# A change to a kernel

A Trainium2 kernel in Tile for eight cores. Each change is traced through the code before it is run; then its result is given, and at the end why.

## The inputs

From the reference program:

~~~python
kernel_name = 'mk_xattn_ffn_d2_seqx_r8_6b52ad'
~~~

The reference program's inputs, by name, type and shape, before any split over the cores:

~~~text
x: bfloat16 [8, 128, 512]
ctx_4096: bfloat16 [8, 128, 512]
L0_xattn_Wt: bfloat16 [128, 128]
L0_xattn_Wp: bfloat16 [128, 128]
L0_xattn_Wg: bfloat16 [128, 128]
L0_xattn_Wz: bfloat16 [128, 16]
L0_xattn_gn_w: bfloat16 [128]
L0_xattn_gn_b: bfloat16 [128]
L0_ffn_weight_q: bfloat16 [512, 512]
L0_ffn_fp8_scales: bfloat16 [2048]
L0_ffn_bias: bfloat16 [512]
L1_xattn_Wq: bfloat16 [1536, 512]
L1_xattn_Wk: bfloat16 [384, 512]
L1_xattn_Wv: bfloat16 [384, 512]
L1_xattn_Wo: bfloat16 [512, 1536]
L1_ffn_kernel: bfloat16 [512, 512]
L1_ffn_bias: bfloat16 [512]
~~~

## The kernel

This version passes the check below.

~~~python
import math
from contextlib import ExitStack
import concourse.bass as bass
import concourse.tile as tile
from concourse import mybir
BF = mybir.dt.bfloat16
F16 = mybir.dt.float16
F32 = mybir.dt.float32
ALU = mybir.AluOpType
ACT = mybir.ActivationFunctionType
AX = mybir.AxisListType
ET = mybir.EngineType
MAGIC = 12582912.0
HB = 1536.0
def input_shard_spec():
    m = ("core_a", "core_b", "hbm")
    return {
        "x": (m, None, None),
        "ctx_4096": (m, None, None),
        "L1_xattn_Wq": (m, None),
        "L1_xattn_Wo": (m, None),
        "L1_ffn_kernel": (None, m),
    }
def kernel(tc, ins, outs):
    nc = tc.nc
    V, A, G, T, S = nc.vector, nc.scalar, nc.gpsimd, nc.tensor, nc.sync
    out = outs[0]
    es = ExitStack()
    with (
        tc.sbuf_pool(name="w", bufs=1) as wp,
        tc.sbuf_pool(name="wk", bufs=2) as sp,
        tc.psum_pool(name="pt", bufs=3) as ptp,
        tc.psum_pool(name="pm", bufs=2) as pmp,
        tc.psum_pool(name="pw", bufs=1) as pwp,
        tc.psum_pool(name="ps", bufs=2) as psp,
        tc.manual_schedule(engines={ET.PE, ET.DVE, ET.Activation, ET.Pool, ET.SP}),
    ):
        def sb(shape, dt, name):
            return wp.tile(shape, dt, name=name)
        def col(name, n=1):
            return wp.tile([128, n], F32, name=name)
        cs = sb([128, 512], BF, "cs")
        xs = sb([128, 512], BF, "xs")
        w0 = {n: sb([128, 128], BF, "n" + n) for n in ("Wp", "Wg", "Wt")}
        wz = sb([128, 16], BF, "wz")
        gnw = sb([128, 1], BF, "gnw")
        gnb = sb([128, 1], BF, "gnb")
        wqn = sb([128, 4, 512], BF, "wqn")
        fsc = sb([128, 4, 4], BF, "fsc")
        b0 = sb([128, 512], BF, "b0")
        b1 = sb([128, 512], BF, "b1")
        wkn = sb([128, 3, 512], BF, "wkn")
        wvn = sb([128, 3, 512], BF, "wvn")
        wqs = sb([96, 2, 512], BF, "wqs")
        wos = sb([64, 1536], BF, "wos")
        kns = sb([128, 4, 64], BF, "kns")
        wqt = sb([128, 4, 2, 96], BF, "wqt")
        wot = sb([128, 12 * 64 + 12], BF, "wot")
        kdt = sb([128, 4, 64], BF, "kdt")
        wqT = sb([128, 8, 4 * 2 * 96], BF, "wqT")
        woT = sb([128, 8, 12 * 64 + 12], BF, "woT")
        kd = sb([128, 8, 4 * 64], BF, "kd")
        evs = [sb([128, 8, 256], BF, f"every{i}") for i in range(2)]
        cc = es.enter_context(tc.collective(replica_groups=[list(range(8))],
                                            shared_outs=[wqT[:], woT[:], kd[:], evs[0][:], evs[1][:]], sems=5))
        S.dma_start(out=cs[:], in_=ins["ctx_4096"][0])
        A.dma_start(out=w0["Wg"][:], in_=ins["L0_xattn_Wg"][:, :])
        S.dma_start(out=xs[:], in_=ins["x"][0])
        A.dma_start(out=wz[:], in_=ins["L0_xattn_Wz"][:, :])
        S.dma_start(out=wqs[:], in_=ins["L1_xattn_Wq"][:, :].rearrange("(b p) k -> p b k", p=96))
        S.dma_start(out=w0["Wp"][:], in_=ins["L0_xattn_Wp"][:, :])
        A.dma_start(out=w0["Wt"][:], in_=ins["L0_xattn_Wt"][:, :])
        A.dma_start(out=fsc[:], in_=ins["L0_ffn_fp8_scales"][:].rearrange("(b p k) -> p b k", p=128, k=4))
        A.dma_start(out=gnw[:], in_=ins["L0_xattn_gn_w"][:].rearrange("(p o) -> p o", o=1))
        nc.scalar.preload_act_table_set("natural_log_exp_and_others")
        S.dma_start(out=wqn[:], in_=ins["L0_ffn_weight_q"][:, :].rearrange("(b p) k -> p b k", p=128))
        S.dma_start(out=wos[:], in_=ins["L1_xattn_Wo"][:, :])
        S.dma_start(out=wkn[:], in_=ins["L1_xattn_Wk"][:, :].rearrange("(b p) k -> p b k", p=128))
        S.dma_start(out=wvn[:], in_=ins["L1_xattn_Wv"][:, :].rearrange("(b p) k -> p b k", p=128))
        wzb = sb([128, 8, 16], BF, "wzb")
        idf = sb([128, 128], F32, "idf")
        gm = sb([128, 8, 16], F32, "gm")
        idb = sb([128, 128], BF, "idb")
        idh = sb([128, 128], F16, "idh")
        wrm = sb([128, 512], BF, "wrm")
        o512 = sb([128, 1], BF, "o512")
        eps = col("eps")
        hb = col("hb")
        vv = sb([128, 2, 4, 97], BF, "vv")
        V.memset(wrm[:], 1.0)
        V.memset(eps[:], 1e-5)
        V.memset(o512[:], 1.0 / 512.0)
        V.memset(hb[:], MAGIC)
        V.memset(vv[:, :, :, 96:97], 1.0)
        G.memset(idf[:], 0.0)
        G.affine_select(out=idf[:], in_=idf[:], compare_op=ALU.not_equal, fill=1.0, base=0,
                        pattern=[[-1, 128]], channel_multiplier=1)
        G.memset(gm[:], 1.0 / 16.0)
        G.affine_select(out=gm[:], in_=gm[:], compare_op=ALU.is_ge, fill=0.0, base=0,
                        pattern=[[-16, 8], [0, 16]], channel_multiplier=1)
        G.affine_select(out=gm[:], in_=gm[:], compare_op=ALU.is_ge, fill=0.0, base=15,
                        pattern=[[16, 8], [0, 16]], channel_multiplier=-1)
        G.tensor_tensor(wzb[:], gm[:], wz[:].unsqueeze(1).to_broadcast([128, 8, 16]), ALU.mult)
        G.dma_start(out=gnb[:], in_=ins["L0_xattn_gn_b"][:].rearrange("(p o) -> p o", o=1))
        G.dma_start(out=kns[:], in_=ins["L1_ffn_kernel"][:, :].rearrange("(b p) f -> p b f", p=128))
        G.dma_start(out=b0[:], in_=ins["L0_ffn_bias"][:].rearrange("(o n) -> o n", o=1).to_broadcast([128, 512]))
        G.dma_start(out=b1[:], in_=ins["L1_ffn_bias"][:].rearrange("(o n) -> o n", o=1).to_broadcast([128, 512]))
        V.tensor_copy(idb[:], idf[:])
        V.tensor_copy(idh[:], idf[:])
        gmf = gm[:].rearrange("p a b -> p (a b)")
        def flat(t):
            return t[:].rearrange("p a b -> p (a b)")
        dm = pwp.tile([128, 512], F32, name="pw")
        def warm(n, t=None):
            for _ in range(n):
                T.matmul((t or dm)[:], lhsT=wrm[:, :128], rhs=wrm[:], start=True, stop=True)
        def tr(srcs, dt=BF):
            p = ptp.tile([128, 1024], dt, name="ptp")
            for i, s in enumerate(srcs):
                T.transpose(p[:, i * 128:(i + 1) * 128], s, (idb if dt is BF else idh)[:])
            return p
        nsc = -1.0 / math.sqrt(96.0)
        def bcast(dst, src, j):
            return cc.remote_dma_broadcast_einops(dst[:], src, remote_sem=cc.sems[j], repeat="R p f -> S p R f")
        junk = sb([128, 512], BF, "junk")
        sc_j = sb([128, 512], BF, "scj")
        warm(4)
        cst = col("cst", 6)
        cmv = col("cmv", 2)
        st = col("xst", 6)
        mv = col("xmv", 2)
        csc = sb([128, 512], BF, "csc")
        cmb = sb([128, 1], BF, "cmb")
        wgT = sb([128, 128], BF, "wgT")
        wzT = sb([128, 128], BF, "wzT")
        uT = sb([128, 128], BF, "uT")
        wpT = sb([128, 128], BF, "wpT")
        gsb = sb([128, 512], F32, "gsb")
        xh = sb([128, 512], BF, "xh")
        lx = col("lx")
        rx = col("rx")
        p = tr([w0["Wg"][:]])
        V.bn_stats(cst[:], cs[:])
        V.bn_aggr(cmv[:], cst[:])
        V.tensor_copy(wgT[:], p[:, :128])
        V.bn_stats(st[:], xs[:])
        V.tensor_scalar(csc[:], cs[:], cmv[:, 0:1], None, ALU.subtract)
        V.bn_aggr(mv[:], st[:])
        V.tensor_copy(cmb[:], cmv[:, 0:1])
        A.activation(lx[:], mv[:, 1:2], ACT.Ln, bias=eps[:])
        A.activation(rx[:], lx[:], ACT.Exp, scale=-0.5)
        pgg = pmp.tile([128, 512], F32, name="pm")
        T.matmul(pgg[:], lhsT=wgT[:], rhs=cs[:], start=True, stop=True)
        pz_ = tr([flat(wzb)])
        V.tensor_copy(wzT[:], pz_[:, :128])
        p = tr([w0["Wp"][:]])
        V.tensor_copy(wpT[:], p[:, :128])
        pz = psp.tile([128, 128], F32, name="ps")
        T.matmul(pz[:], lhsT=w0["Wt"][:], rhs=wzT[:], start=True, stop=True)
        A.copy(uT[:], pz[:])
        V.tensor_scalar(xh[:], xs[:], mv[:, 0:1], rx[:], ALU.subtract, ALU.mult)
        A.copy(gsb[:], pgg[:])
        pwq = ptp.tile([128, 4, 2, 96], BF, name="ptp")
        def q_tr(d):
            for b in range(2):
                T.transpose(pwq[:, d, b, :], wqs[:, b, d * 128:(d + 1) * 128], idb[:96, :96])
        q_tr(0)
        q_tr(1)
        pu = psp.tile([128, 512], F32, name="ps")
        T.matmul(pu[:], lhsT=uT[:], rhs=csc[:], start=True, stop=True)
        pp = pmp.tile([128, 512], F32, name="pm")
        T.matmul(pp[:], lhsT=wpT[:], rhs=xh[:], start=True, stop=True)
        pub = pmp.tile([128, 1], F32, name="pm")
        T.matmul(pub[:], lhsT=uT[:], rhs=cmb[:], start=True, stop=True)
        umv = col("umv", 4)
        A.activation(sc_j[:], pu[:], ACT.Square, accum_out=umv[:, 2:3])
        arow = col("arow")
        V.scalar_tensor_tensor(junk[:], pp[:], 1.0, gsb[:], ALU.mult, ALU.mult, accum_out=arow[:])
        V.tensor_copy(umv[:, 0:1], pub[:])
        V.tensor_scalar(umv[:, 3:4], umv[:, 0:1], umv[:, 0:1], None, ALU.mult)
        V.scalar_tensor_tensor(umv[:, 1:2], umv[:, 2:3], 1.0 / 512, umv[:, 3:4], ALU.mult, ALU.add)
        wd = sb([128, 4, 4, 128], BF, "wd")
        fs32 = col("fs32", 4)
        V.tensor_copy(fs32[:], fsc[:, 2, :])
        def wd_block(b, eng, k0=0, k1=4):
            eng.tensor_tensor(wd[:, b, k0:k1], wqn[:, b, k0 * 128:k1 * 128].rearrange("p (k c) -> p k c", k=k1 - k0),
                              fsc[:, b, k0:k1].unsqueeze(2).to_broadcast([128, k1 - k0, 128]), ALU.mult)
        wd_block(0, G)
        wd_block(1, G)
        for k in range(3):
            A.activation(wd[:, 2, k, :], wqn[:, 2, k * 128:(k + 1) * 128], ACT.Copy, scale=fs32[:, k:k + 1])
        q_tr(2)
        q_tr(3)
        warm(1)
        cT = sb([128, 4, 128], BF, "cT")
        pa_ = pmp.tile([128, 1], F32, name="pm")
        T.matmul(pa_[:], lhsT=gmf, rhs=arow[:], start=True, stop=True)
        pg = psp.tile([128, 2], F32, name="ps")
        T.matmul(pg[:], lhsT=gmf, rhs=umv[:, 0:2], start=True, stop=True)
        pc = tr([cs[:, i * 128:(i + 1) * 128] for i in range(4)])
        warm(1)
        gs = col("gs", 4)
        at = col("at", 6)
        wd_block(3, V)
        A.activation(at[:, 0:1], pa_[:], ACT.Square, scale=256.0)
        A.activation(gs[:, 2:3], pg[:, 0:1], ACT.Square)
        V.tensor_scalar(gs[:, 3:4], pg[:, 1:2], gs[:, 2:3], 0.0, ALU.subtract, ALU.max)
        A.activation(at[:, 1:2], at[:, 0:1], ACT.Ln, scale=gs[:, 3:4], bias=eps[:])
        A.activation(at[:, 2:3], at[:, 1:2], ACT.Exp, scale=-0.5)
        wd_block(2, V, 3, 4)
        al = col("al")
        base = sb([128, 512], F32, "base")
        V.scalar_tensor_tensor(base[:], xs[:], mv[:, 0:1], csc[:], ALU.subtract, ALU.add)
        gnw32 = col("gnw32")
        V.tensor_scalar(gnw32[:], gnw[:], 256.0, None, ALU.mult)
        V.scalar_tensor_tensor(al[:], pa_[:], at[:, 2:3], gnw32[:], ALU.mult, ALU.mult)
        x1b = sb([128, 512], BF, "x1b")
        V.scalar_tensor_tensor(x1b[:], pu[:], al[:], base[:], ALU.mult, ALU.add)
        base2 = sb([128, 512], F32, "base2")
        G.tensor_tensor(base2[:], base[:], b0[:], ALU.add)
        A.activation(wqt[:].rearrange("p a b c -> p (a b c)"), pwq[:].rearrange("p a b c -> p (a b c)"), ACT.Copy, scale=nsc)
        inc_q = bcast(wqT, wqt[:].rearrange("p a b c -> p (a b c)"), 0)
        A.copy(flat(cT), pc[:, :512])
        wkT = sb([128, 4, 384], BF, "wkT")
        wvT = sb([128, 4, 384], BF, "wvT")
        kT = sb([96, 4, 256], BF, "kT")
        kvs = [(dst, src[:, b, d * 128:(d + 1) * 128]) for dst, src in ((wkT, wkn), (wvT, wvn))
               for d in range(4) for b in range(3)]
        def kv_tr(j):
            return tr([s for _, s in kvs[j * 8:j * 8 + 8]])
        def kv_ev(j, p):
            if j == 0:
                A.copy(flat(wkT)[:, 0:1024], p[:])
            elif j == 1:
                V.tensor_copy(flat(wkT)[:, 1024:1536], p[:, :512])
                A.copy(flat(wvT)[:, 0:512], p[:, 512:])
            else:
                A.copy(flat(wvT)[:, 512:1536], p[:])
        def k_mm(xT, j, hs, eng=None):
            pk = pmp.tile([96, 4, 128], F32, name="pm") if j else psp.tile([96, 4, 128], F32, name="ps")
            for i, h in enumerate(hs):
                for d in range(4):
                    T.matmul(pk[:, i, :], lhsT=wkT[:, d, h * 96:(h + 1) * 96], rhs=xT[:, d, :],
                             start=d == 0, stop=d == 3)
            (V.tensor_copy if eng is V else A.copy)(kT[:, hs[0]:hs[-1] + 1, j * 128:(j + 1) * 128], pk[:, :len(hs), :])
        pvs = []
        def vv_ev(eng=V):
            pv, j = pvs.pop()
            (A.copy if eng is A else V.tensor_copy)(vv[:, j, :, 0:96], pv[:])
        def vv_mm(xT, j, eng, ev=True):
            pv = pmp.tile([128, 4, 96], F32, name="pm") if j else psp.tile([128, 4, 96], F32, name="ps")
            for d in range(4):
                T.matmul(pv[:].rearrange("p a b -> p (a b)"), lhsT=xT[:, d, :], rhs=wvT[:, d, :], start=d == 0, stop=d == 3)
            pvs.append((pv, j))
            if ev:
                vv_ev(eng)
        wdT = sb([128, 4, 512], BF, "wdT")
        pwd = [ptp.tile([128, 2, 4, 128], BF, name="ptp") for _ in range(2)]
        for bs_ in ((0, 2, 3), (1,)):
            for k2 in range(2):
                for b in bs_:
                    for k in range(2):
                        T.transpose(pwd[k2][:, k, b, :], wd[:, b, k2 * 2 + k, :], idb[:])
        A.copy(wdT[:, 0:2, :].rearrange("p a b -> p (a b)"), pwd[0][:].rearrange("p a b c -> p (a b c)"))
        V.tensor_copy(wdT[:, 2:4, :].rearrange("p a b -> p (a b)"), pwd[1][:].rearrange("p a b c -> p (a b c)"))
        V.tensor_copy(gs[:, 0:1], pg[:, 0:1])
        p = tr([x1b[:, i * 128:(i + 1) * 128] for i in range(4)])
        x1T = sb([128, 4, 128], BF, "x1T")
        V.tensor_copy(flat(x1T), p[:, :512])
        p0 = kv_tr(0)
        py = psp.tile([128, 512], F32, name="ps")
        for k in range(4):
            T.matmul(py[:], lhsT=x1T[:, k, :], rhs=wdT[:, k, :], start=k == 0, stop=k == 3)
        ssq = col("ssq", 3)
        A.activation(sc_j[:], x1b[:], ACT.Square, accum_out=ssq[:, 0:1])
        A.activation(ssq[:, 1:2], ssq[:, 0:1], ACT.Ln, scale=1.0 / 512, bias=eps[:])
        r1 = col("r1")
        A.activation(r1[:], ssq[:, 1:2], ACT.Exp, scale=-0.5)
        x1p = sb([128, 512], F32, "x1p")
        V.scalar_tensor_tensor(x1p[:], pu[:], al[:], base2[:], ALU.mult, ALU.add)
        U16 = mybir.dt.uint16
        kab = sb([128, 4, 64], BF, "kab")
        km = sb([128, 3, 64], BF, "km")
        am = wp.tile([64, 3], F32, name="am")
        kt = sb([128, 4, 64], F32, "kt")
        kR = sb([128, 2, 64], F32, "kR")
        def kq_a0():
            V.tensor_scalar(kab[:].bitcast(U16), kns[:].bitcast(U16), 0x7FFF, None, ALU.bitwise_and)
            V.tensor_tensor(km[:, 0:2, :], kab[:, 0:2, :], kab[:, 2:4, :], ALU.max)
            V.tensor_tensor(km[:, 2, :], km[:, 0, :], km[:, 1, :], ALU.max)
        def kq_a1():
            pk_ = ptp.tile([64, 128], BF, name="ptp")
            T.transpose(pk_[:], km[:, 2, :], idb[:])
            V.tensor_reduce(am[:, 0:1], pk_[:], axis=AX.X, op=ALU.max)
            V.tensor_scalar(am[:, 1:2], am[:, 0:1], 1e-30, 1.0 / 127.0, ALU.max, ALU.mult)
            V.reciprocal(am[:, 2:3], am[:, 1:2])
        def kq_b():
            pR = pmp.tile([128, 2, 64], F32, name="pm")
            for j in range(2):
                T.matmul(pR[:, j, :], lhsT=am[:, 1 + j:2 + j].to_broadcast([64, 128]), rhs=idf[:64, :64], start=True, stop=True)
            A.copy(kR[:], pR[:])
            G.tensor_tensor(kt[:], kns[:], kR[:, 1, :].unsqueeze(1).to_broadcast([128, 4, 64]), ALU.mult)
            G.tensor_scalar(kt[:], kt[:], MAGIC, -MAGIC, ALU.add, ALU.add)
            G.tensor_tensor(kdt[:], kt[:], kR[:, 0, :].unsqueeze(1).to_broadcast([128, 4, 64]), ALU.mult)
        kv_ev(0, p0)
        kq_a0()
        p1 = kv_tr(1)
        A.copy(flat(wkT)[:, 1024:1536], p1[:, :512])
        p2 = kv_tr(2)
        x2 = sb([128, 512], F32, "x2")
        bmv = col("bmv", 6)
        V.scalar_tensor_tensor(x2[:], py[:], r1[:], x1p[:], ALU.mult, ALU.add, accum_out=bmv[:, 2:3])
        V.tensor_scalar(bmv[:, 3:4], bmv[:, 2:3], bmv[:, 2:3], -1.0 / (512.0 * 512.0), ALU.mult, ALU.mult)
        V.tensor_scalar(bmv[:, 0:1], bmv[:, 2:3], 1.0 / 512, None, ALU.mult)
        V.tensor_scalar(bmv[:, 4:5], bmv[:, 3:4], eps[:], None, ALU.add)
        A.activation(sc_j[:], x2[:], ACT.Square, accum_out=bmv[:, 5:6])
        l2 = col("l2")
        r2 = col("r2")
        A.activation(l2[:], bmv[:, 5:6], ACT.Ln, scale=1.0 / 512, bias=bmv[:, 4:5])
        A.activation(r2[:], l2[:], ACT.Exp, scale=-0.5)
        V.tensor_copy(flat(wvT)[:, 0:512], p1[:, 512:])
        kq_a1()
        k_mm(cT, 0, [0, 1, 2, 3])
        V.tensor_copy(flat(wvT)[:, 512:1536], p2[:])
        x2n = sb([128, 512], BF, "x2n")
        xT2 = sb([128, 4, 128], BF, "xT2")
        pxs = []
        for j in range(2):
            h = slice(256 * j, 256 * j + 256)
            V.tensor_scalar(x2n[:, h], x2[:, h], bmv[:, 0:1], r2[:], ALU.subtract, ALU.mult)
            pxs.append(tr([x2n[:, i * 128:(i + 1) * 128] for i in range(2 * j, 2 * j + 2)]))
        for j in range(2):
            (A.copy if j else V.tensor_copy)(flat(xT2)[:, 256 * j:256 * j + 256], pxs[j][:, :256])
        vv_mm(cT, 0, A)
        cc.wait_inc(cc.sems[0], inc_q, acquire=[wqT[:]])
        R = col("R", 4)
        G.tensor_tensor(R[:, 0:1], umv[:, 0:1], gs[:, 0:1], ALU.subtract)
        G.tensor_tensor(R[:, 0:1], R[:, 0:1], al[:], ALU.mult)
        G.tensor_tensor(R[:, 1:2], mv[:, 0:1], gnb[:], ALU.add)
        G.tensor_tensor(R[:, 1:2], R[:, 1:2], cmv[:, 0:1], ALU.add)
        G.tensor_tensor(R[:, 2:3], R[:, 1:2], R[:, 0:1], ALU.add)
        qT = sb([96, 16, 128], BF, "qT")
        osb = sb([128, 16, 96], BF, "osb")
        of = flat(osb)
        oT = sb([128, 12, 128], BF, "oT")
        mn = col("mn", 16)
        rs = col("rs", 16)
        def q_half(g, u, eng):
            pq = ptp.tile([96, 2, 128], F32, name="ptp")
            for i in range(2):
                h = g * 4 + u * 2 + i
                for d in range(4):
                    o = (d * 2 + h % 2) * 96
                    T.matmul(pq[:, i, :], lhsT=wqT[:, h // 2, o:o + 96], rhs=xT2[:, d, :], start=d == 0, stop=d == 3)
            (V.tensor_copy if eng is V else A.copy)(qT[:, g * 4 + u * 2:g * 4 + u * 2 + 2, :], pq[:])
        def q_mm(g, eng=None):
            pq = pmp.tile([96, 4, 128], F32, name="pm")
            for i in range(4):
                h = g * 4 + i
                for d in range(4):
                    o = (d * 2 + h % 2) * 96
                    T.matmul(pq[:, i, :], lhsT=wqT[:, h // 2, o:o + 96], rhs=xT2[:, d, :], start=d == 0, stop=d == 3)
            (V.tensor_copy if eng is V else A.copy)(qT[:, g * 4:g * 4 + 4, :], pq[:])
        Ps, PTs = {}, {}
        def s_half(g, u):
            if u == 0:
                Ps[g] = sp.tile([128, 4, 256], BF, name="P")
            ps = psp.tile([128, 2, 256], F32, name="ps")
            for i in range(2):
                T.matmul(ps[:, i, :], lhsT=qT[:, g * 4 + u * 2 + i, :], rhs=kT[:, g, :], start=True, stop=True)
            h0 = g * 4 + u * 2
            V.tensor_reduce(mn[:, h0:h0 + 2], ps[:], axis=AX.X, op=ALU.min)
            for i in range(2):
                A.activation(Ps[g][:, u * 2 + i, :], ps[:, i, :], ACT.Exp, bias=mn[:, h0 + i:h0 + i + 1], scale=-1.0)
        def s_mm(g):
            s_half(g, 0)
            s_half(g, 1)
        def p_tr(g):
            P = Ps[g]
            p = tr([P[:, i, s * 128:(s + 1) * 128] for i in range(4) for s in range(2)])
            PT = sp.tile([128, 8, 128], BF, name="PT")
            V.tensor_copy(flat(PT), p[:])
            PTs[g] = PT
        def v_mm(g):
            PT = PTs[g]
            po = pmp.tile([128, 4, 97], F32, name="pm")
            for i in range(4):
                for s in range(2):
                    T.matmul(po[:, i, :], lhsT=PT[:, i * 2 + s, :], rhs=vv[:, s, g, :], start=s == 0, stop=s == 1)
            V.reciprocal(rs[:, g * 4:g * 4 + 4], po[:, :, 96])
            V.tensor_tensor(osb[:, g * 4:g * 4 + 4, :], po[:, :, 0:96],
                            rs[:, g * 4:g * 4 + 4].unsqueeze(2).to_broadcast([128, 4, 96]), ALU.mult)
        def o_tr(g):
            p = tr([of[:, i * 128:(i + 1) * 128] for i in range(3 * g, 3 * g + 3)])
            A.copy(oT[:, 3 * g:3 * g + 3, :].rearrange("p a b -> p (a b)"), p[:, :384])
        def w_mm(g):
            for k in range(3 * g, 3 * g + 3):
                T.matmul(pw[:].rearrange("p (r n) -> p r n", r=8), lhsT=oT[:, k, :],
                         rhs=woT[:, :, k * 64:(k + 1) * 64], start=k == 0, stop=k == 8)
        bq = sb([128, 512], F32, "bq")
        bs = col("bs", 3)
        def kw_bias(i):
            if i == 0:
                V.tensor_reduce(bs[:, 2:3], b1[:], axis=AX.X, op=ALU.max, apply_absolute_value=True)
                V.tensor_scalar(bs[:, 0:1], bs[:, 2:3], 1e-30, 1.0 / 32767.0, ALU.max, ALU.mult)
                V.reciprocal(bs[:, 1:2], bs[:, 0:1])
            else:
                G.tensor_scalar(bq[:], b1[:], bs[:, 1:2], MAGIC, ALU.mult, ALU.add)
                G.tensor_scalar(bq[:], bq[:], -MAGIC, bs[:, 0:1], ALU.add, ALU.mult)
        wob = sb([128, 12], BF, "wob")
        wob32 = col("wob32", 12)
        k_mm(xT2, 1, [0], V)
        q_half(0, 0, A)
        q_half(0, 1, V)
        k_mm(xT2, 1, [1], A)
        s_half(0, 0)
        s_half(0, 1)
        q_half(1, 0, V)
        q_half(1, 1, V)
        vv_mm(xT2, 1, V, False)
        s_mm(1)
        p_tr(0)
        q_mm(2)
        k_mm(xT2, 1, [2, 3], A)
        vv_ev()
        s_mm(2)
        po_ = pwp.tile([128, 12, 64], BF, name="pw")
        for k in range(12):
            T.transpose(po_[:, k, :], wos[:, k * 128:(k + 1) * 128], idb[:64, :64])
        pom = pmp.tile([128, 12], F32, name="pm")
        for k in range(12):
            T.matmul(pom[:, k:k + 1], lhsT=wos[:, k * 128:(k + 1) * 128], rhs=o512[:64], start=True, stop=True)
        V.tensor_copy(wot[:, 0:768], flat(po_))
        V.tensor_copy(wot[:, 768:780], pom[:])
        inc_o = bcast(woT, wot[:], 1)
        kq_b()
        inc_k = bcast(kd, flat(kdt), 2)
        q_mm(3)
        p_tr(1)
        v_mm(0)
        o_tr(0)
        kw_bias(0)
        s_mm(3)
        p_tr(2)
        v_mm(1)
        o_tr(1)
        kw_bias(1)
        cc.wait_inc(cc.sems[1], inc_o, acquire=[woT[:]])
        pw = pwp.tile([128, 512], F32, name="pw")
        cc.wait_inc(cc.sems[2], inc_k, acquire=[kd[:]])
        V.tensor_reduce(wob32[:], woT[:, :, 768:780].rearrange("p r k -> p k r"), axis=AX.X, op=ALU.add)
        V.tensor_copy(wob[:], wob32[:])
        w_mm(0)
        v_mm(2)
        p_tr(3)
        o_tr(2)
        w_mm(1)
        v_mm(3)
        w_mm(2)
        x2w = sb([128, 512], F32, "x2w")
        V.tensor_tensor(x2w[:], pw[:], x2[:], ALU.add)
        o_tr(3)
        pm3 = pmp.tile([128, 1], F32, name="pm")
        for k in range(12):
            T.matmul(pm3[:], lhsT=oT[:, k, :], rhs=wob[:, k:k + 1], start=k == 0, stop=k == 11)
        pw3 = [psp.tile([128, 256], F32, name="ps") for j in range(2)]
        HV = (slice(0, 256), slice(256, 512))
        HG = (slice(0, 256), slice(256, 513))
        c = col("c", 16)
        V.tensor_scalar(c[:, 0:1], pm3[:], bmv[:, 0:1], None, ALU.add)
        x3 = sb([128, 513], F32, "x3")
        G.memset(x3[:, 512:513], 127e-30)
        for j in range(2):
            for k in range(9, 12):
                T.matmul(pw3[j][:].rearrange("p (r n) -> p r n", r=4), lhsT=oT[:, k, :],
                         rhs=woT[:, 4 * j:4 * j + 4, k * 64:(k + 1) * 64], start=k == 9, stop=k == 11)
            V.scalar_tensor_tensor(x3[:, HV[j]], pw3[j][:], c[:, 0:1], x2w[:, HV[j]], ALU.subtract, ALU.add)
        dm2 = pwp.tile([128, 512], F32, name="pw")
        warm(5, dm2)
        G.tensor_tensor(R[:, 3:4], R[:, 2:3], c[:, 0:1], ALU.add)
        for j in range(2):
            V.tensor_reduce(c[:, 4 + j:5 + j], x3[:, HG[j]], axis=AX.X, op=ALU.max, apply_absolute_value=True)
        V.tensor_scalar(c[:, 6:7], c[:, 4:5], c[:, 5:6], 1.0 / 127.0, ALU.max, ALU.mult)
        V.reciprocal(c[:, 7:8], c[:, 6:7])
        xr = sb([128, 512], F16, "xr")
        for j in range(2):
            V.tensor_scalar(xr[:, HV[j]], x3[:, HV[j]], c[:, 7:8], HB, ALU.mult, ALU.add)
        A.activation(sc_j[:], x3[:, 0:512], ACT.Square, accum_out=c[:, 8:9])
        A.activation(c[:, 9:10], c[:, 8:9], ACT.Ln, scale=1.0 / 512, bias=eps[:])
        A.activation(c[:, 10:11], c[:, 9:10], ACT.Exp, scale=-0.5)
        A.activation(c[:, 11:12], c[:, 10:11], ACT.Copy, scale=c[:, 6:7])
        xT3 = sb([128, 4, 128], BF, "xT3")
        for j in range(2):
            warm(1, dm2)
            p = tr([xr[:, i * 128:(i + 1) * 128] for i in range(2 * j, 2 * j + 2)], F16)
            V.tensor_scalar(flat(xT3)[:, HV[j]], p[:, :256], HB, None, ALU.subtract)
        warm(1, dm2)
        pf = [pmp.tile([128, 256], F32, name="pm") for j in range(2)]
        for kk in range(2):
            for j in range(2):
                for k in range(2 * kk, 2 * kk + 2):
                    T.matmul(pf[j][:].rearrange("p (r n) -> p r n", r=4), lhsT=xT3[:, k, :],
                             rhs=kd[:, 4 * j:4 * j + 4, k * 64:(k + 1) * 64], start=k == 0, stop=k == 3)
        y = sb([128, 513], F32, "y")
        G.memset(y[:, 512:513], 127e-30)
        ym = col("ym", 6)
        for j in range(2):
            V.scalar_tensor_tensor(y[:, HV[j]], pf[j][:], c[:, 11:12], bq[:, HV[j]], ALU.mult, ALU.add)
        for j in range(2):
            V.tensor_reduce(ym[:, j:j + 1], y[:, HG[j]], axis=AX.X, op=ALU.max, apply_absolute_value=True)
        V.tensor_scalar(ym[:, 4:5], ym[:, 0:1], ym[:, 1:2], 1.0 / 127.0, ALU.max, ALU.mult)
        V.tensor_scalar(ym[:, 3:4], ym[:, 4:5], -HB, R[:, 3:4], ALU.mult, ALU.add)
        V.reciprocal(ym[:, 2:3], ym[:, 4:5])
        x3p = sb([128, 512], F32, "x3p")
        yr = sb([128, 512], F16, "yr")
        for j in range(2):
            if j == 0:
                A.activation(x3p[:, HV[j]], x3[:, HV[j]], ACT.Identity, bias=ym[:, 3:4])
            else:
                G.tensor_scalar(x3p[:, HV[j]], x3[:, HV[j]], ym[:, 3:4], None, ALU.add)
            V.tensor_scalar(yr[:, HV[j]], y[:, HV[j]], ym[:, 2:3], HB, ALU.mult, ALU.add)
        incs = []
        for j in range(2):
            mine = sb([128, 256], BF, f"mine{j}")
            V.scalar_tensor_tensor(mine[:], yr[:, HV[j]], ym[:, 4:5], x3p[:, HV[j]], ALU.mult, ALU.add)
            incs.append(bcast(evs[j], mine[:], 3 + j))
        def store(j):
            for r in range(2):
                (S if r else A).dma_start(out=out[4 * r:4 * r + 4, :, HV[j]].rearrange("r p f -> p r f"),
                                          in_=evs[j][:, 4 * r:4 * r + 4, :])
        for j in range(2):
            cc.wait_inc(cc.sems[3 + j], incs[j], acquire=[evs[j][:]])
            if j == 1:
                es.close()
            store(j)
~~~

## The check

Each version is built for the chip and then run in the instruction-level simulator with its race detector on. The run must end, and the outputs must be finite and agree with the reference within bounds. A version can fail by a data race, a semaphore race, a deadlock, NaN or inf, wrong values, a read of memory that it has not written, or a refusal by the build. The simulator fills memory that was never written with NaN and refuses most reads of bytes that still belong to an earlier tile. Tile gives a tile its slot at its first write; tiles of one tag take their slots in the order in which the code first writes them, while other ready work may be reordered; a deadlock over slots is found when the kernel is built. The race detector takes semaphore waits and drains, with what follows from them, as order. Queue order serves between TensorE's matmuls and transposes, except in the row-tile case below; on another engine it does not order a compute instruction's write after an earlier compute instruction's read, whatever the distance. It also counts as data races, when nothing orders them, two engines on one PSUM bank and 32-partition quadrant, reads included; two matmuls from different row tiles of one tiling mode into one bank and quadrant; and two Pool instructions in which different Q7 cores both read or both write the same 16 partitions, the cores being counted from each operand's start partition. A wait on an engine's compute instruction covers its earlier compute instructions. Most reads of SBUF or PSUM bytes last written under another tensor's name are refused, padding included.

## Change 1, to the kernel above

~~~diff
--- before.py
+++ after.py
@@ -70,10 +70,10 @@
         S.dma_start(out=wqs[:], in_=ins["L1_xattn_Wq"][:, :].rearrange("(b p) k -> p b k", p=96))
         S.dma_start(out=w0["Wp"][:], in_=ins["L0_xattn_Wp"][:, :])
         A.dma_start(out=w0["Wt"][:], in_=ins["L0_xattn_Wt"][:, :])
-        A.dma_start(out=fsc[:], in_=ins["L0_ffn_fp8_scales"][:].rearrange("(b p k) -> p b k", p=128, k=4))
-        A.dma_start(out=gnw[:], in_=ins["L0_xattn_gn_w"][:].rearrange("(p o) -> p o", o=1))
         nc.scalar.preload_act_table_set("natural_log_exp_and_others")
+        S.dma_start(out=fsc[:], in_=ins["L0_ffn_fp8_scales"][:].rearrange("(b p k) -> p b k", p=128, k=4))
         S.dma_start(out=wqn[:], in_=ins["L0_ffn_weight_q"][:, :].rearrange("(b p) k -> p b k", p=128))
+        S.dma_start(out=gnw[:], in_=ins["L0_xattn_gn_w"][:].rearrange("(p o) -> p o", o=1))
         S.dma_start(out=wos[:], in_=ins["L1_xattn_Wo"][:, :])
         S.dma_start(out=wkn[:], in_=ins["L1_xattn_Wk"][:, :].rearrange("(b p) k -> p b k", p=128))
         S.dma_start(out=wvn[:], in_=ins["L1_xattn_Wv"][:, :].rearrange("(b p) k -> p b k", p=128))
@@ -169,19 +169,21 @@
         pu = psp.tile([128, 512], F32, name="ps")
         T.matmul(pu[:], lhsT=uT[:], rhs=csc[:], start=True, stop=True)
         pp = pmp.tile([128, 512], F32, name="pm")
-        T.matmul(pp[:], lhsT=wpT[:], rhs=xh[:], start=True, stop=True)
         pub = pmp.tile([128, 1], F32, name="pm")
         T.matmul(pub[:], lhsT=uT[:], rhs=cmb[:], start=True, stop=True)
+        T.matmul(pp[:], lhsT=wpT[:], rhs=xh[:], start=True, stop=True)
         umv = col("umv", 4)
         A.activation(sc_j[:], pu[:], ACT.Square, accum_out=umv[:, 2:3])
         arow = col("arow")
-        V.scalar_tensor_tensor(junk[:], pp[:], 1.0, gsb[:], ALU.mult, ALU.mult, accum_out=arow[:])
         V.tensor_copy(umv[:, 0:1], pub[:])
         V.tensor_scalar(umv[:, 3:4], umv[:, 0:1], umv[:, 0:1], None, ALU.mult)
-        V.scalar_tensor_tensor(umv[:, 1:2], umv[:, 2:3], 1.0 / 512, umv[:, 3:4], ALU.mult, ALU.add)
-        wd = sb([128, 4, 4, 128], BF, "wd")
         fs32 = col("fs32", 4)
         V.tensor_copy(fs32[:], fsc[:, 2, :])
+        gnw32 = col("gnw32")
+        V.tensor_scalar(gnw32[:], gnw[:], 256.0, None, ALU.mult)
+        V.scalar_tensor_tensor(umv[:, 1:2], umv[:, 2:3], 1.0 / 512, umv[:, 3:4], ALU.mult, ALU.add)
+        V.scalar_tensor_tensor(junk[:], pp[:], 1.0, gsb[:], ALU.mult, ALU.mult, accum_out=arow[:])
+        wd = sb([128, 4, 4, 128], BF, "wd")
         def wd_block(b, eng, k0=0, k1=4):
             eng.tensor_tensor(wd[:, b, k0:k1], wqn[:, b, k0 * 128:k1 * 128].rearrange("p (k c) -> p k c", k=k1 - k0),
                               fsc[:, b, k0:k1].unsqueeze(2).to_broadcast([128, k1 - k0, 128]), ALU.mult)
@@ -194,16 +196,16 @@
         warm(1)
         cT = sb([128, 4, 128], BF, "cT")
         pa_ = pmp.tile([128, 1], F32, name="pm")
-        T.matmul(pa_[:], lhsT=gmf, rhs=arow[:], start=True, stop=True)
         pg = psp.tile([128, 2], F32, name="ps")
         T.matmul(pg[:], lhsT=gmf, rhs=umv[:, 0:2], start=True, stop=True)
+        T.matmul(pa_[:], lhsT=gmf, rhs=arow[:], start=True, stop=True)
         pc = tr([cs[:, i * 128:(i + 1) * 128] for i in range(4)])
         warm(1)
         gs = col("gs", 4)
         at = col("at", 6)
         wd_block(3, V)
+        A.activation(gs[:, 2:3], pg[:, 0:1], ACT.Square)
         A.activation(at[:, 0:1], pa_[:], ACT.Square, scale=256.0)
-        A.activation(gs[:, 2:3], pg[:, 0:1], ACT.Square)
         V.tensor_scalar(gs[:, 3:4], pg[:, 1:2], gs[:, 2:3], 0.0, ALU.subtract, ALU.max)
         A.activation(at[:, 1:2], at[:, 0:1], ACT.Ln, scale=gs[:, 3:4], bias=eps[:])
         A.activation(at[:, 2:3], at[:, 1:2], ACT.Exp, scale=-0.5)
@@ -211,8 +213,6 @@
         al = col("al")
         base = sb([128, 512], F32, "base")
         V.scalar_tensor_tensor(base[:], xs[:], mv[:, 0:1], csc[:], ALU.subtract, ALU.add)
-        gnw32 = col("gnw32")
-        V.tensor_scalar(gnw32[:], gnw[:], 256.0, None, ALU.mult)
         V.scalar_tensor_tensor(al[:], pa_[:], at[:, 2:3], gnw32[:], ALU.mult, ALU.mult)
         x1b = sb([128, 512], BF, "x1b")
         V.scalar_tensor_tensor(x1b[:], pu[:], al[:], base[:], ALU.mult, ALU.add)
@@ -295,21 +295,21 @@
             V.tensor_scalar(am[:, 1:2], am[:, 0:1], 1e-30, 1.0 / 127.0, ALU.max, ALU.mult)
             V.reciprocal(am[:, 2:3], am[:, 1:2])
         def kq_b():
-            pR = pmp.tile([128, 2, 64], F32, name="pm")
             for j in range(2):
-                T.matmul(pR[:, j, :], lhsT=am[:, 1 + j:2 + j].to_broadcast([64, 128]), rhs=idf[:64, :64], start=True, stop=True)
-            A.copy(kR[:], pR[:])
+                T.matmul(pRv[:, j, :], lhsT=am[:, 1 + j:2 + j].to_broadcast([64, 128]), rhs=idf[:64, :64], start=True, stop=True)
+        def kq_c():
+            A.copy(kR[:], pRv)
             G.tensor_tensor(kt[:], kns[:], kR[:, 1, :].unsqueeze(1).to_broadcast([128, 4, 64]), ALU.mult)
             G.tensor_scalar(kt[:], kt[:], MAGIC, -MAGIC, ALU.add, ALU.add)
             G.tensor_tensor(kdt[:], kt[:], kR[:, 0, :].unsqueeze(1).to_broadcast([128, 4, 64]), ALU.mult)
         kv_ev(0, p0)
         kq_a0()
         p1 = kv_tr(1)
-        A.copy(flat(wkT)[:, 1024:1536], p1[:, :512])
         p2 = kv_tr(2)
         x2 = sb([128, 512], F32, "x2")
         bmv = col("bmv", 6)
         V.scalar_tensor_tensor(x2[:], py[:], r1[:], x1p[:], ALU.mult, ALU.add, accum_out=bmv[:, 2:3])
+        V.tensor_copy(flat(wkT)[:, 1024:1536], p1[:, :512])
         V.tensor_scalar(bmv[:, 3:4], bmv[:, 2:3], bmv[:, 2:3], -1.0 / (512.0 * 512.0), ALU.mult, ALU.mult)
         V.tensor_scalar(bmv[:, 0:1], bmv[:, 2:3], 1.0 / 512, None, ALU.mult)
         V.tensor_scalar(bmv[:, 4:5], bmv[:, 3:4], eps[:], None, ALU.add)
@@ -321,7 +321,16 @@
         V.tensor_copy(flat(wvT)[:, 0:512], p1[:, 512:])
         kq_a1()
         k_mm(cT, 0, [0, 1, 2, 3])
-        V.tensor_copy(flat(wvT)[:, 512:1536], p2[:])
+        A.copy(flat(wvT)[:, 512:1536], p2[:])
+        po_ = pwp.tile([128, 12, 64], BF, name="pw")
+        for k in range(12):
+            T.transpose(po_[:, k, :], wos[:, k * 128:(k + 1) * 128], idb[:64, :64])
+        pR = pmp.tile([128, 2, 70], F32, name="pm")
+        pom = pR[:].rearrange("p a b -> p (a b)")[:, 128:140]
+        pRv = pR[:].rearrange("p a b -> p (a b)")[:, 0:128].rearrange("p (a b) -> p a b", a=2)
+        for k in range(12):
+            T.matmul(pom[:, k:k + 1], lhsT=wos[:, k * 128:(k + 1) * 128], rhs=o512[:64], start=True, stop=True)
+        kq_b()
         x2n = sb([128, 512], BF, "x2n")
         xT2 = sb([128, 4, 128], BF, "xT2")
         pxs = []
@@ -412,50 +421,43 @@
         k_mm(xT2, 1, [0], V)
         q_half(0, 0, A)
         q_half(0, 1, V)
+        V.tensor_copy(wot[:, 0:768], flat(po_))
+        V.tensor_copy(wot[:, 768:780], pom)
+        inc_o = bcast(woT, wot[:], 1)
+        kq_c()
+        inc_k = bcast(kd, flat(kdt), 2)
         k_mm(xT2, 1, [1], A)
         s_half(0, 0)
         s_half(0, 1)
         q_half(1, 0, V)
         q_half(1, 1, V)
-        vv_mm(xT2, 1, V, False)
+        k_mm(xT2, 1, [2, 3], V)
         s_mm(1)
         p_tr(0)
         q_mm(2)
-        k_mm(xT2, 1, [2, 3], A)
-        vv_ev()
+        q_mm(3)
         s_mm(2)
-        po_ = pwp.tile([128, 12, 64], BF, name="pw")
-        for k in range(12):
-            T.transpose(po_[:, k, :], wos[:, k * 128:(k + 1) * 128], idb[:64, :64])
-        pom = pmp.tile([128, 12], F32, name="pm")
-        for k in range(12):
-            T.matmul(pom[:, k:k + 1], lhsT=wos[:, k * 128:(k + 1) * 128], rhs=o512[:64], start=True, stop=True)
-        V.tensor_copy(wot[:, 0:768], flat(po_))
-        V.tensor_copy(wot[:, 768:780], pom[:])
-        inc_o = bcast(woT, wot[:], 1)
-        kq_b()
-        inc_k = bcast(kd, flat(kdt), 2)
-        q_mm(3)
         p_tr(1)
+        vv_mm(xT2, 1, V)
+        s_mm(3)
         v_mm(0)
+        p_tr(2)
+        kw_bias(0)
+        v_mm(1)
+        kw_bias(1)
         o_tr(0)
-        kw_bias(0)
-        s_mm(3)
-        p_tr(2)
-        v_mm(1)
-        o_tr(1)
-        kw_bias(1)
         cc.wait_inc(cc.sems[1], inc_o, acquire=[woT[:]])
         pw = pwp.tile([128, 512], F32, name="pw")
         cc.wait_inc(cc.sems[2], inc_k, acquire=[kd[:]])
+        w_mm(0)
+        p_tr(3)
+        v_mm(2)
+        o_tr(1)
+        w_mm(1)
+        v_mm(3)
         V.tensor_reduce(wob32[:], woT[:, :, 768:780].rearrange("p r k -> p k r"), axis=AX.X, op=ALU.add)
         V.tensor_copy(wob[:], wob32[:])
-        w_mm(0)
-        v_mm(2)
-        p_tr(3)
         o_tr(2)
-        w_mm(1)
-        v_mm(3)
         w_mm(2)
         x2w = sb([128, 512], F32, "x2w")
         V.tensor_tensor(x2w[:], pw[:], x2[:], ALU.add)
~~~

### Trace

1. The diff, hunk by hunk.
 - Loads: `fsc` and `gnw` move from the A queue to the S queue.
 - L0 head: the `pub` matmul moves before `pp` (tag `pm`). `arow`'s V instruction moves after the `umv` chain, and `gnw32` moves up.
 - `pg` (tag `ps`) is written before `pa_` (tag `pm`), and the two ACT squares swap.
 - `kq_b` is split into matmuls and `kq_c`, on a shared `pR` [128,2,70] of tag `pm`.
 - `wkT`'s third slice moves from A to V, and the `p2` evacuation moves from V to A.
 - `po_` (tag `pw`), `pom` and `kq_b` move before the `x2n` work.
 - Middle: both broadcasts (sems 1 and 2) move up. The order of `k_mm`, `q_mm`, `vv_mm`, `s_mm`, `v_mm`, `o_tr` and `w_mm` changes, and `wob` is reduced later.

2. Loads. `wd_block(0, G)` reads `fsc` and `wqn`; `V.tensor_scalar(gnw32[:], gnw[:], 256.0, ...)` reads `gnw`. Each is a tile written by one DMA, and Tile makes the reader wait for that DMA whichever queue issued it. `gnw32` is still written before `al` reads it, so the move leaves no unwritten read.

3. Does the `pm` ring (2 slots) survive the swap of `pub` and `pp`? First writes are now `pgg`, `pub`, `pp`, `pa_`. `pp` needs `pgg` released, and `A.copy(gsb[:], pgg[:])` stands earlier. `pa_` needs `pub` released, and `V.tensor_copy(umv[:, 0:1], pub[:])` stands earlier on V, before anything that waits for `pa_`. On V, `umv[:, 1:2]` waits for A's `accum_out=umv[:, 2:3]`, which needs only `pu`. `arow` then needs `pp` and `gsb`. No edge points forward in the code.

4. `pg` and `pa_`. The `pg` matmul reads `umv[:, 0:2]`, both columns written by V above it. The `ps` order is `pz`, `pu`, `pg`: `pg` takes the slot that `A.copy(uT[:], pz[:])` freed. A reads `pg[:, 0:1]` and V reads `pg[:, 1:2]` in one bank. V's instruction also consumes `gs[:, 2:3]` from A's, so those two are ordered by data. The later V copy to `gs[:, 0:1]` follows too.

5. The `ptp` ring (3) around `p1` and `p2`: `p`(x1b), `p0`, `p1`, `p2`, `pk_`, then two `pxs`. `p2` needs `p`(x1b), which `x1T`'s copy on V frees. `pk_` needs `p0`, freed by `kv_ev(0)` on A. `pxs[0]` needs `p1`, whose two readers are now both on V: the `wkT` copy after `x2`, and `flat(wvT)[:, 0:512]`. `pxs[1]` needs `pk_` or `p2`, the latter freed by `A.copy(flat(wvT)[:, 512:1536], p2[:])`.
 Could that A copy wait on something behind `pxs`? On A it follows the `kT` copy of `k_mm(cT, 0, ...)`. That needs `wkT` (A 0:1024, V 1024:1536) and a `ps` slot. `pu` is freed by `x1p` on V. All of these stand before `pxs`, so there is no cycle.

6. Is `wkT` complete before `k_mm(cT, 0)`? It holds 4*384 = 1536 columns, 1024 from A and 512 from V, both in code before the matmuls. `wvT` gets 512 from V and 1024 from A before `vv_mm(cT, 0, A)`. Widths match: `p2` has 1024 columns.

7. `po_` in `pw` (1 slot). The previous holder is `dm`, last written by the second `warm(1)` near `pc`. No `warm` without `dm2` follows. `po_` is 12*64*2 = 1536 B, in one 2 KiB bank. Its reader `V.tensor_copy(wot[:, 0:768], flat(po_))` stands before `pw` is created. `wos` is loaded on S and the PE waits for it.

8. The shared `pR`. Flat size is 140 fp32 = 560 B, one bank. `pom` is columns 128:140; `pRv` is 0:128 split as 2x64. `pRv` is a closure name, assigned before `kq_b()` is called. All 14 matmuls use `start=True, stop=True` on their own columns. The Trainium skill's PSUM page says `first_mm` clears the bits but not the data, so `pRv`'s writes leave `pom`'s sums standing.
 Different row tiles? `wos`/`o512[:64]` and `am`/`idf[:64, :64]` both have K=64 starting at partition 0, so they sit on the same rows.
 `am` is written by V in `kq_a1`, before.

9. V reads `pom` and A reads `pRv`: one bank, two engines, no data link. Is this a bank conflict? Both are accesses to one tile, `pR`, and Tile serializes any same-bank pair from two engines within a tensor, so `A.copy(kR[:], pRv)` waits for V's copy. V's earlier work there is `k_mm(xT2,1,[0])` and `q_half(0,1)`; neither needs `kR`. That closes it without a cycle.

10. How long is `pR` held? From `pom` to `kq_c`. In between only `k_mm(xT2, 1, [0], V)` takes `pm`, in the other slot. The next, `k_mm(xT2,1,[1],A)`, comes after `kq_c`. Afterwards `[2,3]`, `q_mm(2)`, `q_mm(3)`, `vv_mm` and four `po` are each evacuated at once. The old long hold of `pv` is gone.

11. Broadcasts. `wot` has both halves written by V before `bcast(woT, ..., 1)`; `kdt` by G before the third. Sems 1 and 2 keep one broadcast each, with their own waits and `inc` values. Destinations `woT` and `kd` are bufs=1 tiles that no one writes locally, so earlier arrival overwrites nothing. The issuing engine inside the helper is not printed.

12. Attention order by hand.
 - g=0: `kT[:,0]` and `qT` 0..3 are ready before `s_half(0,0)`. g=1: `k_mm` [1] and `q_half(1,*)` come before `s_mm(1)`. g=2,3: `k_mm` [2,3], `q_mm(2)` and `q_mm(3)` come before.
 - `P` (2): P2 needs `p_tr(0)`, earlier; P3 needs `p_tr(1)`, earlier.
 - `PT` (2): PT2 needs `v_mm(0)`, which stands before `p_tr(2)`; PT3 needs `v_mm(1)`, before `p_tr(3)`.
 - `vv[:, 1]` is written by `vv_mm(xT2, 1, V)` before `v_mm(0)`; `pvs` holds one entry at its pop.

13. Tail. `o_tr(g)` reads columns 384g..384g+383, i.e. heads 4g..4g+3, written by `v_mm(g)`: the orders 0, 1, 2 hold. `w_mm(0)` runs after `o_tr(0)`, after the acquire of `woT`, with `start` at k=0 and `stop` at k=8 over 0,1,2. `wob` is written before `pm3`. PE's `woT` read relied on the acquire, not on V's reduce, as the `wqT` readers do.

14. Weighing. Every slot release and data edge runs forward in code order, and no arithmetic changes. The riskiest new access is `A.copy(kR[:], pRv)` beside V's read of `pom` in the same bank; the single tile `pR`, whose same-bank accesses Tile orders, closes it. The forecast is a pass, with remaining doubt in the unprinted collective helper.

Verdict before the run: it passes the check (chance of passing: 87 in 100).

### Result

The version passed the check.

## Why change 1 passed

A near version deadlocked:

~~~text
concourse.bass_interp.DeadlockException: Deadlock detected!
Tile pm_474 (needed by I-475, InstMatmult from kernel.py::243) is waiting for a slot of tag 'pm' (without tag= or offset=, a tile's tag is its name) of pool 'pm' (bufs=2); all of that tag's slots are held by pm_424, pm_437.
If the tiles on a line above must be live at the same time, raise bufs= for their tag or give some of them another tag.
Core 0, ins I-476, InstMatmult from kernel.py::243 deadlocked waiting for instruction I-475, InstMatmult from kernel.py::243 to start in instruction I-476
[cut]
~~~

From that version to this one:

~~~diff
--- before.py
+++ after.py
@@ -296,10 +296,8 @@
             V.reciprocal(am[:, 2:3], am[:, 1:2])
         def kq_b():
-            pR = pmp.tile([128, 2, 64], F32, name="pm")
             for j in range(2):
-                T.matmul(pR[:, j, :], lhsT=am[:, 1 + j:2 + j].to_broadcast([64, 128]), rhs=idf[:64, :64], start=True, stop=True)
-            return pR
-        def kq_c(pR):
-            A.copy(kR[:], pR[:])
+                T.matmul(pRv[:, j, :], lhsT=am[:, 1 + j:2 + j].to_broadcast([64, 128]), rhs=idf[:64, :64], start=True, stop=True)
+        def kq_c():
+            A.copy(kR[:], pRv)
             G.tensor_tensor(kt[:], kns[:], kR[:, 1, :].unsqueeze(1).to_broadcast([128, 4, 64]), ALU.mult)
             G.tensor_scalar(kt[:], kt[:], MAGIC, -MAGIC, ALU.add, ALU.add)
@@ -328,8 +326,10 @@
         for k in range(12):
             T.transpose(po_[:, k, :], wos[:, k * 128:(k + 1) * 128], idb[:64, :64])
-        pom = pmp.tile([128, 12], F32, name="pm")
+        pR = pmp.tile([128, 2, 70], F32, name="pm")
+        pom = pR[:].rearrange("p a b -> p (a b)")[:, 128:140]
+        pRv = pR[:].rearrange("p a b -> p (a b)")[:, 0:128].rearrange("p (a b) -> p a b", a=2)
         for k in range(12):
             T.matmul(pom[:, k:k + 1], lhsT=wos[:, k * 128:(k + 1) * 128], rhs=o512[:64], start=True, stop=True)
-        pR = kq_b()
+        kq_b()
         x2n = sb([128, 512], BF, "x2n")
         xT2 = sb([128, 4, 128], BF, "xT2")
@@ -423,7 +423,7 @@
         q_half(0, 1, V)
         V.tensor_copy(wot[:, 0:768], flat(po_))
-        V.tensor_copy(wot[:, 768:780], pom[:])
+        V.tensor_copy(wot[:, 768:780], pom)
         inc_o = bcast(woT, wot[:], 1)
-        kq_c(pR)
+        kq_c()
         inc_k = bcast(kd, flat(kdt), 2)
         k_mm(xT2, 1, [1], A)
~~~

The weak place is tag `pm`, which has `bufs=2`. `pom` and the `kq_b` result are now produced before the `x2n` work but read only after `k_mm(xT2, 1, [0], V)`, which itself needs a `pm` slot.

In the near version they were two tiles, `pom = pmp.tile([128, 12], ...)` and `pR = pmp.tile([128, 2, 64], ...)`. The message says a matmul's `pm_474` waits while `pm_424` and `pm_437` hold all slots. These are `pom` and `pR`, the two `pm` tiles written before the `k_mm` tile and still unread there; the step of 13 from 424 to 437 fits `pom` and its twelve matmuls. The waiting tile is that of `k_mm`, the next one of the tag. Their readers could not free them. On V the copy of `pom` follows the evacuations of `k_mm` and `q_half(0, 1, V)`; on A the `kR` copy follows `q_half(0, 0, A)`, whose matmuls come after `k_mm` on the tensor queue.

Here `pR = pmp.tile([128, 2, 70], F32, name="pm")` holds both: columns 0:128 and 128:140, 560 bytes, one bank. `k_mm` takes the other slot, which is free because the readers of `pp` and `pa_` stand earlier. The next `pm` tile, `k_mm(xT2, 1, [1], A)`, stands after both readers. The slot rule comes from the message and the code. V and A now read one bank, but within one tile, so Tile orders the reads.

The trace in hindsight. The forecast was right. Step 10 decided it: between `pom` and `kq_c` only one `pm` tile is taken, so one slot for `pR` suffices. Steps 8 and 9 close the price of sharing, the flags and the two readers in one bank. Step 11 rested on the helper behind `bcast`, which is not printed; the pass settles that doubt for the simulator, as it does the bank question of step 9. The chip was not run.

To carry over. When PSUM results are produced earlier but still read late, count the tag's live slots at every allocation between the write and the last read; two small results can share one tile if it fits a bank and their matmuls do not disturb each other.
